# A change to a kernel

A Trainium2 kernel in raw Bass. Each change is traced through the code before it is run; then its result is given, and at the end why.

## The inputs

The reference program's inputs, by name, type and shape:

~~~text
L0_attn_x: float32 [4, 1024, 128]
L0_attn_qkv_w: float32 [384, 128]
L0_attn_temperature: float32 [16, 1, 1]
L0_attn_proj_w: float32 [128, 128]
L0_attn_proj_b: float32 [128]
L0_ffn_weight_q: int8 [128, 128]
L0_ffn_weight_scale: float32 [128]
L0_ffn_bias: float32 [128]
L1_attn_Wq: float32 [128, 128]
L1_attn_Wk: float32 [128, 128]
L1_attn_Wv: float32 [128, 128]
L1_attn_q_gamma: float32 [8]
L1_attn_q_beta: float32 [8]
L1_attn_k_gamma: float32 [8]
L1_attn_k_beta: float32 [8]
L1_attn_Wo: float32 [128, 128]
L1_attn_bo: float32 [128]
L1_ffn_w_gate: int32 [384, 128]
L1_ffn_w_up: int32 [384, 128]
L1_ffn_w_down: int32 [128, 384]
~~~

## The kernel

This version passes the check below. Parts that the changes do not touch are left out, as marked.

~~~python
from contextlib import ExitStack
import numpy as np
import concourse.bass as bass
from concourse import mybir
ALU = mybir.AluOpType
ACT = mybir.ActivationFunctionType
AX = mybir.AxisListType
F32 = mybir.dt.float32
F32R = mybir.dt.float32r
BF16 = mybir.dt.bfloat16
I32 = mybir.dt.int32
I8 = mybir.dt.int8
P = 128
B, S, C = 4, 1024, 128
H, D = 16, 8
GH = 4
GB = H // GH
HR = P // GH
HALF = 512
NH2 = S // HALF
KT = S // P
TC = HALF // P
NCH = B * S // HALF
HID = 384
NJ = HID // P
PARTS = 2
PRODUCTS = PARTS * PARTS
SLOTS = 3
PS = 6
KB = 3
VB = 3
YA = 4
ACC, SIDE = 6, 7
# ... lines 34 to 40 left out
PASSES = [(layer, c // NH2, c % NH2, g) for layer, c in CHUNKS for g in range(GB)]
NP = len(PASSES)
# ... lines 43 to 50 left out
STEPS = []
FIRST, LAST_STEP = [], []
for p_, (layer_, b_, qh_, g_) in enumerate(PASSES):
# ... lines 54 to 58 left out
NS = len(STEPS)
# ... lines 60 to 65 left out
LN_UNITS = [("dve", "ln_stats", 0, 1.3), ("dve", "ln_aggr", 0, 1.2), ("dve", "ln_rs1", 0, 1.0),
            ("dve", "ln_rs2", 0, 1.2), ("dve", "ln_out", 0, 1.0)]
PREP = [("pe", "qkv", t, 0.6) for t in range(TC)] + \
# ... lines 69 to 79 left out
LAST = [("dve", "bias", 0, 0.7), ("pe", "attnT", 0, 0.7), ("pe", "proj", 0, 0.8)] + LN_UNITS + [("pe", "normT", 0, 1.5)] + \
       [("pe", w, j, 0.8) for j in range(NJ) for w in ("gate", "up")] + \
# ... lines 82 to 92 stand in the diff
        at.append(at[-1] + act_time(s) + (0.6 if STEPS[s][6] else 0.0))
    at += [at[-1] + 2.0, at[-1] + 4.0]
    jobs = []
    for c in range(2, NCH):
        after = first_slot(passes_of(0, c // NH2 * NH2 - NH2 - 1)[-1]) + 3 if c >= 2 * NH2 else 0
        jobs.append(dict(name="prep", c=c, after=after, due=first_slot(passes_of(0, c // NH2 * NH2)[0]) - 4))
    for c in range(NCH):
        after = LAST_STEP[passes_of(0, c)[-1]] + 4
        jobs.append(dict(name="mid", c=c, after=after, due=min(first_slot(passes_of(1, c)[0]) - 4, after + 28)))
    for c in range(NCH - 1):
        after = LAST_STEP[passes_of(1, c)[-1]] + 4
        jobs.append(dict(name="last", c=c, after=after, due=min(after + 32, NS)))
    jobs.append(dict(name="consts", c=0, after=3, due=16))
    for j in jobs:
# ... lines 107 to 122 stand in the diff
        done = False
        for p in range(NP):
            if LAST_STEP[p] + 3 == s:
                out[s].append((None, p, "pe", "turn", p))
                dve, lag, done = max(dve, at[s + 1] + 1.0) + 0.7, lag + 0.75, True
        for j in live:
            if done or not started(j):
# ... lines 130 to 135 stand in the diff
            out[s].append((j["name"], j["c"], e, what, k))
            j["n"] += 1
# ... lines 138 to 150 left out
                j["ready"] = dve
    for j in jobs:
# ... lines 153 to 166 stand in the diff
FILL = number_fills()
def slot_of(name, c, what, k):
    for s, items in enumerate(SIDE_ORDER):
# ... lines 170 to 176 stand in the diff
        if p >= GB:
            for c in range(b * NH2, b * NH2 + (NH2 if layer == 0 else qh + 1)):
# ... lines 179 to 184 stand in the diff
check_order()
class Chain:
    def __init__(self, eng, sem):
        self.eng, self.sem, self.n = eng, sem, 0
    def step(self, ins):
        self.n += 1
        ins.then_inc(self.sem, 1)
        return self.n
    def need(self):
        self.eng.wait_ge(self.sem, self.n)
    def link(self, ins):
        self.step(ins)
        self.need()
def bc(ap, shape):
    return ap.to_broadcast(shape)
# ... lines 200 to 203 left out
    ch.link(v.scalar_tensor_tensor(out=t, in0=y, scalar=-0.5, in1=y, op0=ALU.mult, op1=ALU.mult))
    ch.link(v.tensor_tensor(t, t, x, ALU.mult))
    ch.link(v.scalar_tensor_tensor(out=y, in0=t, scalar=1.5, in1=y, op0=ALU.add, op1=ALU.mult))
# ... lines 207 to 210 left out
def program(nc, a, ctx):
    sb = lambda n, s, d: ctx.enter_context(nc.sbuf_tensor(n, s, d))
    sem = lambda n: ctx.enter_context(nc.semaphore(n))
    parts_dram = nc.dram_tensor("parts_scratch", (2, 2, B, GB * P, S), F32, kind="Internal").ap()
    shift_dram = nc.dram_tensor("shift_scratch", (GH * PARTS, HALF), F32, kind="Internal").ap()
    x_all = sb("x_all", [P, NCH, TC, C], F32)
    ya = sb("ya", [P, YA, TC, C], F32)
    v_all = sb("v_all", [P, 2, 2, KT, C], F32)
    w_qkv = sb("w_qkv", [P, 2, 3 * C], F32)
# ... lines 220 to 223 left out
    w_hid = sb("w_hid", [P, 2, HID], F32R)
    w_down = sb("w_down", [P, HID], F32)
    vecs = sb("vecs", [P, 4, C], F32)
    temp = sb("temp", [P, H], F32)
    gb = sb("gb", [P, 2, 2, D], F32)
# ... lines 229 to 231 left out
    ident = sb("ident", [P, P], F32)
    ident_b = sb("ident_b", [P, P], BF16)
    q_st = sb("q_st", [P, KB, HALF], F32R)
    k_st = sb("k_st", [P, KB, S], F32R)
    v_st = sb("v_st", [P, VB, KT, GH, HR], F32)
# ... lines 237 to 241 left out
    future = sb("future", [P, P], F32)
    row_max = sb("row_max", [P, GH, TC], F32)
    shift_parts = sb("shift_parts", [P, 4, GH, PARTS, TC], F32R)
# ... lines 245 to 251 stand in the diff
            "qkv": sb(f"{name}_qkv", [P, TC, 3 * C], F32), "sq": sb(f"{name}_sq", [P, TC, 2 * C], F32),
            "qk": sb(f"{name}_qk", [P, TC, 2 * C], F32), "st": sb(f"{name}_st", [P, 3, TC * 32], F32),
            "part": sb(f"{name}_part", [P, 2, PARTS, HALF], F32R),
        }
    tok = {}
    for name in ("mid", "last"):
        tok[name] = {
            "st": sb(f"{name}_tok", [P, 7, 2 * TC], F32), "bn": sb(f"{name}_bn", [P, TC, 6], F32),
            "y1": sb(f"{name}_y1", [P, TC, C], F32), "y2": sb(f"{name}_y2", [P, TC, C], F32),
            "yT": sb(f"{name}_yT", [P, HALF], F32),
        }
    yTp = sb("yTp", [P, PARTS, HALF], F32R)
    cst = sb("cst", [P, 3, 2 * H], F32)
    yo = sb("yo", [P, TC, C], F32)
    xq = sb("xq", [P, TC, C], BF16)
# ... lines 267 to 272 stand in the diff
    def slot(k):
        q = k % SLOTS
        return ps[:, 2 * q:2 * q + 2, :]
    w_in, late_in = sem("w_in"), sem("late_in")
    pool_consts, flags_made, late_consts = sem("pool_consts"), sem("flags_made"), sem("late_consts")
    rows_in = [sem(f"rows_in{n}") for n in range(KB)]
    more_rows_in = sem("more_rows_in")
    v_in, more_v_in = sem("v_in"), sem("more_v_in")
    scores_ready = sem("scores_ready")
    probs_ready = sem("probs_ready")
    masked = sem("masked")
    sums_ready = sem("sums_ready")
# ... lines 285 to 290 stand in the diff
    qk_ready = named("qk_ready")
    parts_ready = named("parts_ready")
    parts_out = named("parts_out")
    own = {n: sem(f"{n}_own") for n in ("prep", "mid", "last", "turn")}
    xq_ready = sem("xq_ready")
    attn_ready, norm_ready = {n: sem(f"{n}_attn") for n in tok}, {n: sem(f"{n}_norm") for n in tok}
    tanh_ready, out_ready, y_out = sem("tanh_ready"), sem("out_ready"), sem("y_out")
    row_scores, row_read, shift_made = sem("row_scores"), sem("row_read"), sem("shift_made")
    shiftT_ps, shift_copied, shift_own = sem("shiftT_ps"), sem("shift_copied"), sem("shift_own")
# ... lines 300 to 307 stand in the diff
        return b * NH2 + (NH2 if layer == 0 else qh + 1)
    block = ctx.enter_context(nc.Block())
# ... lines 310 to 318 stand in the diff
        def load_rows(p):
            layer, b, qh, g = PASSES[p]
            sp.wait_ge(parts_out[layer_job[layer]], 16 * NOUT * chunks_needed(layer, b, qh))
            if p >= KB:
                sp.wait_ge(scores_ready, 2 * FIRST[p - KB + 1])
# ... lines 324 to 326 left out
        def store_parts(name, c, u):
            sp.wait_ge(parts_ready[name], c * 2 + (2 - u))
            view = parts_dram[layer_job.index(name), u, c // NH2].rearrange("(r y) s -> r y s", y=PRODUCTS)
# ... lines 330 to 355 stand in the diff
                         (w_hid_i[:, 1, :], a["w_up"]),
                         (w_hid_i[:, 2, :].rearrange("p (j c) -> p j c", j=NJ),
                          a["w_down"].rearrange("(j p) c -> p j c", p=P)),
                         (vecs[:, 0, :], a["b_proj"].partition_broadcast(P)),
                         (vecs[:, 1, :], a["s_ffn"].partition_broadcast(P)),
                         (vecs[:, 2, :], a["b_ffn"].partition_broadcast(P)),
# ... lines 362 to 372 stand in the diff
        far_scores = sp.value_load(far_any[0:1, 0:1], min_val=0, max_val=1)
        def shift_rows(p):
            sp.wait_ge(shift_copied, p + 1)
            sp.dma_start(shift_dram.rearrange("r (t q) -> (r t) q", q=P), shiftT[:]).then_inc(shift_out, 16)
            sp.wait_ge(shift_out, p * 16 + 16)
# ... lines 378 to 380 left out
        todo = [(first_slot(p), 0, "shifts", p, None) for p in range(NP)]
# ... lines 382 to 387 left out
        for name in job:
            for c in range(2 if name == "prep" else 0, NCH):
# ... lines 390 to 396 stand in the diff
                if what == "shifts":
                    if shifted:
# ... lines 399 to 412 left out
        for name in job:
            sp.wait_ge(parts_out[name], 16 * NOUT * NCH)
    @block.gpsimd
    def _(pool):
        g_ = nc.gpsimd
        g_.memset(ident[:], 0.0).then_inc(pool_consts, 1)
# ... lines 419 to 435 stand in the diff
                                  .rearrange("p t (h d) -> p t h d", d=D))
        def load_v(p):
            layer, b, qh, g = PASSES[p]
            if p >= VB:
                pool.wait_ge(sums_ready, FIRST[p - VB + 1])
            pool.wait_ge(v_stored[layer_job[layer]], chunks_needed(layer, b, qh))
            copy_v(p, slice(0, keys_of(layer, qh) // P)).then_inc(v_in, 1)
        def mask(s):
            for pr in range(2):
                k = 2 * s + pr
                pool.wait_ge(probs_ready, k + 1)
                block_ = probs[:, k % PS, :, 0:P]
                g_.affine_select(out=block_, in_=block_, compare_op=ALU.is_ge, fill=0.0, base=0,
# ... lines 449 to 462 stand in the diff
        todo = [(s + 1, 0, "mask", s) for s in range(NS) if STEPS[s][4]]
        for p in range(1, NP):
# ... lines 465 to 470 left out
        todo.sort(key=lambda x: x[:2])
        for _, _, what, n in todo:
# ... lines 473 to 478 left out
    @block.scalar
    def _(act):
# ... lines 481 to 486 stand in the diff
                act.wait_ge(side_filled, FILL[None, p - 2, "turn", p - 2] + 1)
            nc.scalar.activation(oT[:, p % 2, :], acc, ACT.Copy).then_inc(sums_copied, 1)
        for s in range(NS):
            p, kt, lo, w, m, first, last = STEPS[s]
# ... lines 491 to 505 left out
            if STEPS[s - 2][6]:
                copy_sums(STEPS[s - 2][0])
# ... lines 508 to 513 stand in the diff
        def turn4(src, dst, idn):
# ... lines 515 to 521 stand in the diff
            if what == "turn":
                pe.wait_ge(sums_copied, k + 1)
                last_ = turn4(lambda t: oT[:, k % 2, t * P:(t + 1) * P], side, ident)
            elif what == "attnT":
                if name == "mid" and c == 0:
                    pe.wait_ge(late_consts, 1)
# ... lines 528 to 538 stand in the diff
                last_ = turn4(lambda t: xq[:, t, :], side_b, ident_b)
            elif what == "ffn":
# ... lines 541 to 555 stand in the diff
                               start=(n == 0), stop=(n == PARTS - 1))
            elif what == "down":
                for j in range(NJ):
                    last_ = mm(side[:, k * P:(k + 1) * P], hT[:, j, k * P:(k + 1) * P],
                               w_down[:, j * P:(j + 1) * P], start=(j == 0), stop=(j == NJ - 1))
            last_.then_inc(side_filled, 1)
# ... lines 562 to 572 stand in the diff
                h = k % 2 * 2 + e
                row = slice(h * HR, (h + 1) * HR)
                last_ = mm(slot(k)[:, e, 0:w], k_st[row, p % KB, kt * P:(kt + 1) * P],
# ... lines 576 to 580 left out
        def sums(s):
# ... lines 582 to 596 left out
            last_.then_inc(sums_ready, 1)
        def shifts(p):
            layer, b, qh, g = PASSES[p]
            k = 2 * FIRST[p]
# ... lines 601 to 607 stand in the diff
                if p * NR + r >= 2:
# ... lines 609 to 611 left out
                for kh in range(-(-keys // HALF)):
                    w = min(HALF, keys - kh * HALF)
                    last_ = mm(ps[:, 2 * (r % 2) + kh, 0:w], q_st[row, p % KB, t * P:(t + 1) * P],
                               k_st[row, p % KB, kh * HALF:kh * HALF + w], start=True, stop=True)
                last_.then_inc(row_scores, 1)
# ... lines 617 to 633 stand in the diff
                for k in (2 * s + 3, 2 * s + 4):
# ... lines 635 to 652 left out
    def _(dve):
        v = nc.vector
        tt, ts, stt = v.tensor_tensor, v.tensor_scalar, v.scalar_tensor_tensor
        chain = {n: Chain(dve, own[n]) for n in own}
# ... lines 657 to 663 stand in the diff
            ch.link(ts(gb[:, :, 0, :], gb[:, :, 0, :], float(D) ** -0.5, None, ALU.mult))
# ... lines 665 to 711 left out
        side_t = side.rearrange("p (t c) -> p t c", t=TC)
        def layernorm(name, what, src, dst):
            ch, s_, bn = chain[name], tok[name]["st"], tok[name]["bn"]
            if what == "ln_stats":
                for t in range(TC):
                    ch.step(v.bn_stats(bn[:, t, :], src[:, t, :]))
                ch.need()
            elif what == "ln_aggr":
                for t in range(TC):
                    ch.step(v.bn_aggr(s_[:, 0, 2 * t:2 * t + 2], bn[:, t, :]))
                ch.need()
                mv = s_[:, 0, :].rearrange("p (t a) -> p t a", a=2)
                ch.link(ts(s_[:, 1, 0:TC], mv[:, :, 1], LN_EPS, None, ALU.add))
            elif what == "ln_rs1":
                rsqrt_begin(v, ch, s_[:, 2, 0:TC], s_[:, 1, 0:TC], s_[:, 3, 0:TC])
                rsqrt_newton(v, ch, s_[:, 2, 0:TC], s_[:, 1, 0:TC], s_[:, 3, 0:TC])
            elif what == "ln_rs2":
                for _ in range(2):
                    rsqrt_newton(v, ch, s_[:, 2, 0:TC], s_[:, 1, 0:TC], s_[:, 3, 0:TC])
            else:
                for t in range(TC):
                    ch.step(ts(dst[:, t, :], src[:, t, :], s_[:, 0, 2 * t:2 * t + 1], s_[:, 2, t:t + 1],
# ... lines 734 to 740 stand in the diff
                by = lambda x: x.rearrange("p t (u c) -> p t u c", c=C)
                per = lambda k: s_[:, k, 0:n].rearrange("p (t u) -> p t u", u=2)
                wide = [P, TC, 2, C]
            else:
                by = lambda x: x.rearrange("p t (h d) -> p t h d", d=D)
                per = lambda k: s_[:, k, 0:n].rearrange("p (t h) -> p t h", t=TC)
                wide = [P, TC, 2 * H, D]
            by_u = lambda x: x.rearrange("p t (u h d) -> p t u h d", u=2, d=D)
            table = lambda k, d: bc(rot[:, k, tiles_of(c), :, d].unsqueeze(3), [P, TC, 2, H, d.stop - d.start])
            if what == "square":
                ch.link(tt(sq[:], qk, qk, ALU.mult))
            elif what == "norms":
                ch.link(v.tensor_reduce(per(0), by(sq[:]), AX.X, ALU.add))
            elif what == "rs1":
                if name == "prep":
                    ch.link(ts(s_[:, 0, 0:n], s_[:, 0, 0:n], 1e-24, None, ALU.max))
                else:
                    ch.link(ts(s_[:, 0, 0:n], s_[:, 0, 0:n], 1.0 / D, LN_EPS, ALU.mult, ALU.add))
                rsqrt_begin(v, ch, s_[:, 1, 0:n], s_[:, 0, 0:n], s_[:, 2, 0:n])
                rsqrt_newton(v, ch, s_[:, 1, 0:n], s_[:, 0, 0:n], s_[:, 2, 0:n])
            elif what == "rs2":
                for _ in range(2):
# ... lines 763 to 768 stand in the diff
                dve.sem_inc(qk_ready[name], 1)
            elif what == "rope0":
                ch.link(tt(by_u(sq[:]), by_u(qk), table(0, slice(0, D)), ALU.mult))
            elif what == "rope1":
                for k in range(2):
                    d = slice(k * (D // 2), (k + 1) * (D // 2))
                    ch.step(tt(by_u(out[:])[:, :, :, :, d], by_u(qk)[:, :, :, :, 1 - k::2], table(1, d), ALU.mult))
                ch.need()
            elif what == "rope2":
# ... lines 778 to 810 stand in the diff
                    ch.link(ts(xs, amax, 1e-6, 1.0 / 127, ALU.max, ALU.mult))
# ... lines 812 to 816 left out
                elif what == "round":
                    ch.link(ts(y2[:], y2[:], -128.0, MAGIC, ALU.max, ALU.add))
                    ch.link(ts(xq[:], y2[:], -MAGIC, None, ALU.add))
                    dve.sem_inc(xq_ready, 1)
                elif what == "ffn_bias":
# ... lines 822 to 828 stand in the diff
            if what == "turn":
# ... lines 830 to 833 left out
                tt(out.rearrange("p t (h d) -> p t h d", d=D), got_[:, :, :, 0:D],
                   bc(rd[:].unsqueeze(3), [P, TC, GH, D]), ALU.mult).then_inc(side_read, 1)
                if g == GB - 1:
# ... lines 837 to 851 stand in the diff
                for t in range(TC):
                    op = stt(out=y2[:, t, :], in0=side_t[:, t, :], scalar=xs[:, t:t + 1], in1=vecs[:, 1, :],
                             op0=ALU.mult, op1=ALU.mult)
                    op.then_inc(side_read, 1) if t == TC - 1 else ch.step(op)
                ch.need()
                got()
# ... lines 858 to 871 stand in the diff
                dve.sem_inc(parts_ready[name], 1)
            elif what == "gate":
                dve.wait_ge(tanh_ready, c * NJ + (k + 1))
                stt(out=th[:], in0=th[:], scalar=1.0, in1=side, op0=ALU.add,
                    op1=ALU.mult).then_inc(side_read, 1)
                got()
            elif what == "up":
# ... lines 879 to 885 stand in the diff
            layer, b, qh, g = PASSES[p]
            ch = shift_chain
            if p == 0:
                dve.wait_ge(pool_consts, POOL_CONSTS + 1)
# ... lines 890 to 901 left out
            tt(shift_parts[:, 0, :, 1, :], m, shift_parts[:, 0, :, 0, :].bitcast(F32),
               ALU.subtract).then_inc(shift_made, 1)
            dve.wait_ge(shiftT_ps, p + 1)
            ch.link(v.tensor_copy(shiftT[:], ps[0:GH * PARTS * TC, 4, 0:P]))
            dve.sem_inc(shift_copied, 1)
        def units(items):
# ... lines 908 to 916 stand in the diff
                units(FIRST_KEYS)
# ... lines 918 to 928 left out
        for n, ch in chain.items():
# ... lines 930 to 968 left out
~~~

## The check

Each version is built for the chip and then run in the instruction-level simulator with its race detector on. The run must end, and the outputs must be finite and agree with the reference within bounds. A version can fail by a data race, a semaphore race, a deadlock, NaN or inf, wrong values, a read of memory that it has not written, or a refusal by the build. The simulator fills memory that was never written with NaN and refuses most reads of bytes that still belong to an earlier tile.

## Change 1, to the kernel above

~~~diff
--- before.py
+++ after.py
@@ -82,11 +82,19 @@
        [("pe", "down", t, 0.3) for t in range(TC)] + \
        [(e, n + "_y" if n == "ln_out" else n, k, t) for e, n, k, t in LN_UNITS]
 CONSTS = [("dve", "weights", 0, 2.0), ("dve", "centre", 0, 2.0), ("dve", "rot", 0, 2.0), ("dve", "rot", 1, 2.0)]
+LAST_END = LAST[:LAST.index(("pe", "gate", 0, 0.8))] + [("pe", "gates", 0, 0.0)] + \
+           [("pe", "downs", 0, 0.0)] + [(e, n + "_y" if n == "ln_out" else n, k, t) for e, n, k, t in LN_UNITS[1:]]
 UNITS = {"prep": PREP, "mid": MID, "last": LAST, "consts": CONSTS}
+def lane(name, c):
+    return "mid" if (name, c) == ("last", NCH - 2) else name
+def norm_number(name, c):
+    return c + 1 if name == "mid" or c < NCH - 2 else NCH + 1 if c == NCH - 2 else NCH - 1
 def act_time(s):
     return 2 * (0.117 + 2 * STEPS[s][3] * 0.00083)
 def pe_time(s):
     return 0.45 + 1.1 * STEPS[s][3] / HALF
+FIRST_KEYS = [("prep", 1, "pe", "qkT", 1), ("prep", 1, "dve", "scale_q", 0), ("prep", 1, "dve", "temp", 0),
+              ("prep", 1, "pe", "qkT", 0)]
 def side_order():
     at = [0.0]
     for s in range(NS):
@@ -107,16 +115,16 @@
         j.update(n=0, ready=0.0)
     jobs.sort(key=lambda j: (j["due"], j["c"]))
     out = [[] for _ in range(NS + 1)]
-    out[0].append(("prep", 1, "pe", "qkT", 1))
-    out[1].append(("prep", 1, "pe", "qkT", 0))
+    out[0] += FIRST_KEYS[:1]
+    out[1] += FIRST_KEYS[1:]
     turns = [LAST_STEP[p] + 3 for p in range(NP)]
     dve, lag, held = at[3], 0.0, 0
     for s in range(2, NS + 1):
         lag = min(max(0.0, lag + (pe_time(s) if s < NS else 1.0) - (at[s + 1] - at[s])), 1.0)
         running = {}
         for j in jobs:
-            if j["n"] < len(UNITS[j["name"]]) and (j["name"] not in running):
-                running[j["name"]] = j
+            if j["n"] < len(UNITS[j["name"]]) and lane(j["name"], j["c"]) not in running:
+                running[lane(j["name"], j["c"])] = j
         live = sorted(running.values(), key=lambda j: (j["due"], j["c"]))
         unit = lambda j: UNITS[j["name"]][j["n"]]
         started = lambda j: j["after"] <= s or (unit(j)[1] == "bias" and j["after"] - 12 <= s)
@@ -130,6 +138,9 @@
                 continue
             e, what, k, cost = unit(j)
             if e != "pe" or j["ready"] > at[s + 1] + 0.8 or s < held or what == "gate" and s + 1 in turns:
+                continue
+            if lane(j["name"], c := j["c"]) == "mid" and j["name"] == "last" and what in ("normT", "gate") and \
+                    any(x["name"] == "last" and x["c"] < c and "down" in [u[1] for u in UNITS["last"][x["n"]:]] for x in jobs):
                 continue
             if lag > 0.8 and j["due"] - s > sum(2.0 if u[0] == "pe" else 0.7 for u in UNITS[j["name"]][j["n"]:]):
                 continue
@@ -153,14 +164,29 @@
         j["left"] = UNITS[j["name"]][j["n"]:]
     return out, jobs
 SIDE_ORDER, JOBS = side_order()
-FIRST_KEYS = [("prep", 1, "pe", "qkT", 1), ("prep", 1, "pe", "qkT", 0)]
-HEAD_ORDER = [("prep", 0, *u[:3]) for u in PREP] + [("prep", 1, *u[:3]) for u in PREP[:-2]]
-END_ORDER = [(j["name"], j["c"], *u[:3]) for j in sorted(JOBS, key=lambda j: j["c"]) for u in j["left"]]
-END_ORDER += [(None, NP - 1, "pe", "turn", NP - 1)] + [("last", NCH - 1, *u[:3]) for u in LAST]
+LEFT = [(j["name"], j["c"], *u[:3]) for j in sorted(JOBS, key=lambda j: j["c"]) for u in j["left"]]
+END = [(None, NP - 1, "pe", "turn", NP - 1)] + [("last", NCH - 1, *u[:3]) for u in LAST_END]
+assert all(x[:2] == ("last", NCH - 2) for x in LEFT), LEFT
+def merged(a, b):
+    def groups(x):
+        out = [[]]
+        for u in x:
+            if u[2] == "pe" or not out[-1]:
+                out.append([])
+            out[-1].append(u)
+        return [g for g in out if g]
+    out, a, b = [], groups(a), groups(b)
+    while a or b:
+        for x in (a, b):
+            if x:
+                out += x.pop(0)
+    return out
+N_END = [x[3] for x in END].index("gates")
+END_ORDER = merged(LEFT, END[:N_END]) + END[N_END:]
 def number_fills():
     out, n = {}, 0
-    for name, c, e, what, k in HEAD_ORDER + [x for items in SIDE_ORDER for x in items] + END_ORDER:
-        if e == "pe":
+    for name, c, e, what, k in [x for items in SIDE_ORDER for x in items] + END_ORDER:
+        if e == "pe" and what not in ("gates", "downs"):
             out[name, c, what, k] = n
             n += 1
     return out
@@ -170,7 +196,7 @@
         for x in items:
             if (x[0], x[1], x[3], x[4]) == (name, c, what, k):
                 return s
-    return -1 if name == "prep" and c < 2 else NS + 1
+    return -1 if name == "prep" and c < 2 else NS + 1 + [(x[0], x[1], x[3], x[4]) for x in END_ORDER].index((name, c, what, k)) / 1000
 def check_order():
     for p, (layer, b, qh, g) in enumerate(PASSES):
         job = ("prep", "mid")[layer]
@@ -179,6 +205,8 @@
                 assert slot_of(job, c, "qkT", 0) < first_slot(p) - 1, (p, c)
         for c in range((b + 2) * NH2, min((b + 3) * NH2, NCH)):
             assert slot_of(job, c, "qkv", TC - 1) > max(FIRST[p - VB + 1], 0) + 3 if p >= VB else True, (p, c)
+    outs = [slot_of("last", c, "ln_out_y", 0) for c in range(NCH)]
+    assert outs == sorted(outs), outs
     for n, (layer, c) in enumerate(CHUNKS[:-YA]):
         turn = slot_of(None, (n + YA) * GB, "turn", (n + YA) * GB)
         assert slot_of(("mid", "last")[layer], c, "attnT", 0) < turn, (layer, c)
@@ -245,7 +273,9 @@
     shiftT = sb("shiftT", [GH * PARTS * TC, P], F32)
     shift_st = sb("shift_st", [P, HALF], F32R)
     ones_st = sb("ones_st", [P, P], F32R)
-    xT = sb("xT", [P, HALF], F32)
+    xT = sb("xT", [P, 2, HALF], F32)
+    warm = sb("warm", [P, HALF], BF16)
+    squares = sb("squares", [P, C], F32)
     job = {}
     for name in ("prep", "mid"):
         job[name] = {
@@ -267,6 +297,7 @@
     xqT = sb("xqT", [P, HALF], BF16)
     hT = sb("hT", [P, NJ, HALF], F32)
     th = sb("th", [P, HALF], F32)
+    th_end = sb("th_end", [P, NJ - 1, HALF], F32)
     ps = ctx.enter_context(nc.psum_tensor("ps", [P, 8, HALF], F32))
     acc, side = ps[:, ACC, :], ps[:, SIDE, :]
     side_b = side.bitcast(BF16)[:, 0:HALF]
@@ -285,6 +316,8 @@
     sums_copied = sem("sums_copied")
     side_filled, side_read = sem("side_filled"), sem("side_read")
     x_in = sem("x_in")
+    warm_ready, head_qkv, norms_ready = sem("warm_ready"), sem("head_qkv"), sem("norms_ready")
+    head_turned, end_filled, h_ready, end_down = sem("head_turned"), sem("end_filled"), sem("h_ready"), sem("end_down")
     named = lambda what: {n: sem(f"{n}_{what}") for n in job}
     qkv_copied = named("qkv_copied")
     v_stored = named("v_stored")
@@ -300,8 +333,11 @@
     shift_out, shift_in = sem("shift_out"), sem("shift_in")
     NOUT = 2 * PARTS
     POOL_CONSTS = 10
-    NLATE = 12 + NCH
+    WARM = 10
+    NLATE = 5 + 12 + NCH
     layer_job = ("prep", "mid")
+    buffers = lambda name, c: job["mid" if (name, c) == ("prep", 1) else name]
+    th_of = lambda j: th[:] if j == 0 else th_end[:, j - 1, :]
     tiles_of = lambda c: slice((c % NH2) * TC, (c % NH2 + 1) * TC)
     ya_of = lambda layer, c: ya[:, CHUNKS.index((layer, c)) % YA]
     def chunks_needed(layer, b, qh):
@@ -310,9 +346,9 @@
     @block.sync
     def _(sp):
         def load_x(c):
-            if c > 0:
-                sp.wait_ge(qkv_copied["prep"], c)
-            sp.dma_start(xT[:], a["xT"][:, c * HALF:(c + 1) * HALF]).then_inc(x_in, 16)
+            if c >= 2:
+                sp.wait_ge(qkv_copied["prep"], c - 1)
+            sp.dma_start(xT[:, c % 2, :], a["xT"][:, c * HALF:(c + 1) * HALF]).then_inc(x_in, 16)
         def rows(p, u, dst, cols, done):
             layer, b, qh, g = PASSES[p]
             sp.dma_start(dst.bitcast(F32), parts_dram[layer, u, b, g * P:(g + 1) * P, cols]).then_inc(done, 16)
@@ -330,26 +366,14 @@
             for p in range(PARTS):
                 y = slice(p, PRODUCTS, PARTS) if u else slice(p * PARTS, (p + 1) * PARTS)
                 sp.dma_start(view[:, y, (c % NH2) * HALF:(c % NH2 + 1) * HALF],
-                             bc(job[name]["part"][:, u, p, :].bitcast(F32).unsqueeze(1), [P, PARTS, HALF])
+                             bc(buffers(name, c)["part"][:, u, p, :].bitcast(F32).unsqueeze(1), [P, PARTS, HALF])
                              ).then_inc(parts_out[name], 16)
         def store_out(c):
             sp.wait_ge(out_ready, c + 1)
             sp.dma_start(a["out"][c * HALF:(c + 1) * HALF, :].rearrange("(t p) c -> p t c", p=P), yo[:]).then_inc(y_out, 16)
         sp.dma_start(w_qkv[:, 0, :], a["w0_qkv"]).then_inc(w_in, 16)
         load_x(0)
-        for dst, src in ((temp[:], a["temp"].partition_broadcast(P)),
-                         (gb[:, 0, 0, :], a["q_gamma"].partition_broadcast(P)),
-                         (gb[:, 0, 1, :], a["k_gamma"].partition_broadcast(P)),
-                         (gb[:, 1, 0, :], a["q_beta"].partition_broadcast(P)),
-                         (gb[:, 1, 1, :], a["k_beta"].partition_broadcast(P))):
-            sp.dma_start(dst, src).then_inc(w_in, 16)
         load_x(1)
-        store_parts("prep", 0, 1)
-        store_parts("prep", 0, 0)
-        sp.wait_ge(parts_out["prep"], 16 * NOUT)
-        rows(0, 1, k_st[:, 0, 0:HALF], slice(0, HALF), rows_in[0])
-        rows(0, 0, q_st[:, 0, :], slice(0, HALF), rows_in[0])
-        load_x(2)
         for dst, src in ((w_qkv[:, 1, :], a["w1_qkv"]),
                          (w_out[:, 0, :], a["w0_proj"]), (w_out[:, 1, :], a["w1_out"]),
                          (w_ffn8[:], a["w0_ffn"]), (w_hid_i[:, 0, :], a["w_gate"]),
@@ -362,11 +386,23 @@
                          (vecs[:, 3, :], a["b_out"].partition_broadcast(P)),
                          (rope[:].rearrange("p t a d -> p t (a d)"), a["rope"].rearrange("(t p) a -> p t a", p=P))):
             sp.dma_start(dst, src).then_inc(late_in, 16)
+        load_x(2)
+        sp.wait_ge(parts_ready["prep"], 1)
+        for y in range(PRODUCTS):
+            sp.dma_start(k_st[y:P:PRODUCTS, 0, 0:HALF].bitcast(F32),
+                         job["prep"]["part"][0:P // PRODUCTS, 1, y % PARTS, :].bitcast(F32)).then_inc(rows_in[0], 16)
+        store_parts("prep", 0, 1)
+        store_parts("prep", 0, 0)
+        sp.wait_ge(parts_ready["prep"], 3)
+        for y in range(PRODUCTS):
+            sp.dma_start(k_st[y:P:PRODUCTS, 0, HALF:S].bitcast(F32),
+                         job["mid"]["part"][0:P // PRODUCTS, 1, y % PARTS, :].bitcast(F32)).then_inc(more_rows_in, 16)
         store_parts("prep", 1, 1)
-        sp.wait_ge(parts_out["prep"], 16 * (NOUT + PARTS))
-        rows(0, 1, k_st[:, 0, HALF:S], slice(HALF, S), more_rows_in)
+        for c in range(2):
+            sp.dma_start(x_all[:, c, :, :], a["x"][c * HALF:(c + 1) * HALF, :]
+                         .rearrange("(t p) c -> p t c", p=P)).then_inc(late_in, 16)
         store_parts("prep", 1, 0)
-        for c in range(NCH):
+        for c in range(2, NCH):
             sp.dma_start(x_all[:, c, :, :], a["x"][c * HALF:(c + 1) * HALF, :]
                          .rearrange("(t p) c -> p t c", p=P)).then_inc(late_in, 16)
         sp.wait_ge(flags_made, 1)
@@ -390,7 +426,7 @@
                 for u in (1, 0):
                     todo.append((slot_of(name, c, "qkT", u) + 1, 1, name, c, u))
         for c in range(NCH):
-            todo.append((slot_of("last", c, "ln_out_y", 0) + 1, 4, "out", c, None))
+            todo.append((slot_of("last", c, "ln_out_y", 0) + (1 if c < NCH - 2 else 0.0005), 4, "out", c, None))
         todo.sort(key=lambda x: x[:2])
         def steps(shifted):
             for _, _, what, n, u in todo:
@@ -419,17 +455,13 @@
         pool.wait_ge(pool_consts, 1)
         g_.affine_select(out=ident[:], in_=ident[:], compare_op=ALU.not_equal, fill=1.0, base=0,
                          pattern=[[-1, P]], channel_multiplier=1).then_inc(pool_consts, 1)
-        g_.memset(future[:], 0.0).then_inc(pool_consts, 1)
         g_.memset(v_st[:, 0], 0.0).then_inc(pool_consts, 1)
-        pool.wait_ge(pool_consts, 4)
-        g_.affine_select(out=future[:], in_=future[:], compare_op=ALU.is_ge, fill=-1e38, base=0,
-                         pattern=[[-1, P]], channel_multiplier=1).then_inc(pool_consts, 1)
+        pool.wait_ge(pool_consts, 3)
         g_.memset(v_st[:, 0, :, :, D:D + 1], 1.0).then_inc(pool_consts, 1)
-        g_.tensor_copy(ident_b[:], ident[:]).then_inc(pool_consts, 1)
         def store_v(name, c):
             pool.wait_ge(qkv_copied[name], c + 1)
             g_.tensor_copy(v_all[:, layer_job.index(name), c // NH2 % 2, tiles_of(c), :],
-                           job[name]["qkv"][:, :, 2 * C:3 * C]).then_inc(v_stored[name], 1)
+                           buffers(name, c)["qkv"][:, :, 2 * C:3 * C]).then_inc(v_stored[name], 1)
         def copy_v(p, t):
             layer, b, qh, g = PASSES[p]
             return g_.tensor_copy(v_st[:, p % VB, t, :, 0:D], v_all[:, layer, b % 2, t, g * GH * D:(g + 1) * GH * D]
@@ -449,14 +481,18 @@
                                  pattern=[[0, 2], [1, P]], channel_multiplier=-1).then_inc(masked, 1)
         store_v("prep", 0)
         pool.wait_ge(v_stored["prep"], 1)
-        pool.wait_ge(pool_consts, 7)
+        pool.wait_ge(pool_consts, 4)
         copy_v(0, slice(0, TC)).then_inc(v_in, 1)
-        g_.memset(v_st[:, 1:VB], 0.0).then_inc(pool_consts, 1)
-        pool.wait_ge(pool_consts, 8)
-        g_.memset(v_st[:, 1:VB, :, :, D:D + 1], 1.0).then_inc(pool_consts, 1)
         store_v("prep", 1)
         pool.wait_ge(v_stored["prep"], 2)
         copy_v(0, slice(TC, KT)).then_inc(more_v_in, 1)
+        g_.memset(v_st[:, 1:VB], 0.0).then_inc(pool_consts, 1)
+        g_.memset(future[:], 0.0).then_inc(pool_consts, 1)
+        pool.wait_ge(pool_consts, 6)
+        g_.memset(v_st[:, 1:VB, :, :, D:D + 1], 1.0).then_inc(pool_consts, 1)
+        g_.affine_select(out=future[:], in_=future[:], compare_op=ALU.is_ge, fill=-1e38, base=0,
+                         pattern=[[-1, P]], channel_multiplier=1).then_inc(pool_consts, 1)
+        g_.tensor_copy(ident_b[:], ident[:]).then_inc(pool_consts, 1)
         pool.wait_ge(pool_consts, 9)
         g_.memset(shift_parts[:].bitcast(F32), 0.0).then_inc(pool_consts, 1)
         g_.memset(ones_st[:].bitcast(F32), 1.0).then_inc(pool_consts, 1)
@@ -481,6 +517,32 @@
         def tanh(c, j):
             act.wait_ge(side_filled, FILL["last", c, "gate", j] + 1)
             nc.scalar.activation(th[:], side, ACT.Tanh, scale=0.5 / 127).then_inc(tanh_ready, 1)
+        def head():
+            for dst, src in ((temp[:], a["temp"].partition_broadcast(P)),
+                             (gb[:, 0, 0, :], a["q_gamma"].partition_broadcast(P)),
+                             (gb[:, 0, 1, :], a["k_gamma"].partition_broadcast(P)),
+                             (gb[:, 1, 0, :], a["q_beta"].partition_broadcast(P)),
+                             (gb[:, 1, 1, :], a["k_beta"].partition_broadcast(P))):
+                act.dma_start(dst, src).then_inc(late_in, 16)
+            done = 0
+            for c in range(2):
+                j = buffers("prep", c)
+                for t in range(TC):
+                    act.wait_ge(head_qkv, c * TC + t + 1)
+                    bank = ps[:, c * TC + t, 0:3 * C]
+                    for u in range(2):
+                        if done:
+                            act.wait_ge(norms_ready, done)
+                        nc.scalar.activation(squares[:], bank[:, u * C:(u + 1) * C], ACT.Square,
+                                             accum_out=j["st"][:, 0, 2 * t + u:2 * t + u + 1]).then_inc(norms_ready, 1)
+                        done += 1
+                    copied = nc.scalar.activation(j["qkv"][:, t, :], bank, ACT.Copy)
+                copied.then_inc(qkv_copied["prep"], 1)
+            act.wait_ge(parts_ready["prep"], 2)
+            for y in range(PRODUCTS):
+                act.dma_start(q_st[y:P:PRODUCTS, 0, :].bitcast(F32),
+                              job["prep"]["part"][0:P // PRODUCTS, 0, y // PARTS, :].bitcast(F32)).then_inc(rows_in[0], 16)
+        head()
         def copy_sums(p):
             act.wait_ge(sums_ready, LAST_STEP[p] + 1)
             if p >= 2:
@@ -508,6 +570,9 @@
         for name, c, e, what, j in END_ORDER:
             if what == "gate":
                 tanh(c, j)
+        for j in range(NJ):
+            act.wait_ge(end_filled, 2 * j + 1)
+            nc.scalar.activation(th_of(j), ps[:, 2 * j, :], ACT.Tanh, scale=0.5 / 127).then_inc(tanh_ready, 1)
     @block.tensor
     def _(pe):
         mm, tp = nc.tensor.matmul, nc.tensor.transpose
@@ -515,7 +580,27 @@
             for t in range(TC):
                 last_ = tp(dst[:, t * P:(t + 1) * P], src(t), idn[:])
             return last_
+        def gates():
+            pe.wait_ge(norm_ready["last"], norm_number("last", NCH - 1))
+            pe.wait_ge(probs_ready, 2 * NS)
+            for j in range(NJ):
+                for u in range(2):
+                    for n in range(PARTS):
+                        last_ = mm(ps[:, 2 * j + u, :], w_hid[:, u, j * P:(j + 1) * P], yTp[:, n, :],
+                                   start=(n == 0), stop=(n == PARTS - 1))
+                    last_.then_inc(end_filled, 1)
+        def downs():
+            pe.wait_ge(h_ready, NJ)
+            for t in range(TC):
+                for j in range(NJ):
+                    last_ = mm(ps[:, t, 0:P], hT[:, j, t * P:(t + 1) * P], w_down[:, j * P:(j + 1) * P],
+                               start=(j == 0), stop=(j == NJ - 1))
+                last_.then_inc(end_down, 1)
         def stage(name, c, what, k):
+            if what == "gates":
+                return gates()
+            if what == "downs":
+                return downs()
             fill = FILL[name, c, what, k]
             if fill:
                 pe.wait_ge(side_read, fill)
@@ -528,11 +613,11 @@
                 pe.wait_ge(attn_ready[name], c + 1)
                 last_ = turn4(lambda t: ya_of(0 if name == "mid" else 1, c)[:, t, :], side, ident)
             elif what == "normT":
-                pe.wait_ge(norm_ready[name], c + 1)
-                last_ = turn4(lambda t: x_all[:, c, t, :] if name == "mid" else tok[name]["y1"][:, t, :], side, ident)
+                pe.wait_ge(norm_ready[lane(name, c)], norm_number(name, c))
+                last_ = turn4(lambda t: x_all[:, c, t, :] if name == "mid" else tok[lane(name, c)]["y1"][:, t, :], side, ident)
             elif what == "proj":
                 for t in range(TC):
-                    last_ = mm(side[:, t * P:(t + 1) * P], tok[name]["yT"][:, t * P:(t + 1) * P],
+                    last_ = mm(side[:, t * P:(t + 1) * P], tok[lane(name, c)]["yT"][:, t * P:(t + 1) * P],
                                w_out[:, 0 if name == "mid" else 1, :], start=True, stop=True)
             elif what == "xqT":
                 pe.wait_ge(xq_ready, c + 1)
@@ -541,15 +626,14 @@
                 for t in range(TC):
                     last_ = mm(side[:, t * P:(t + 1) * P], xqT[:, t * P:(t + 1) * P], w_ffn[:], start=True, stop=True)
             elif what == "qkv":
-                src = xT if name == "prep" else tok[name]["yT"]
+                src = xT[:, c % 2] if name == "prep" else tok[name]["yT"]
                 if name == "prep" and k == 0:
                     pe.wait_ge(x_in, c * 16 + 16)
                 last_ = mm(side[:, 0:3 * C], src[:, k * P:(k + 1) * P], w_qkv[:, 0 if name == "prep" else 1, :],
                            start=True, stop=True)
             elif what == "qkT":
-                if k == 1:
-                    pe.wait_ge(qk_ready[name], c + 1)
-                last_ = turn4(lambda t: job[name]["qk"][:, t, k * C:(k + 1) * C], side, ident)
+                pe.wait_ge(qk_ready[name], 2 * c + 2 - k)
+                last_ = turn4(lambda t: buffers(name, c)["qk"][:, t, k * C:(k + 1) * C], side, ident)
             elif what in ("gate", "up"):
                 for n in range(PARTS):
                     last_ = mm(side, w_hid[:, 0 if what == "gate" else 1, k * P:(k + 1) * P], yTp[:, n, :],
@@ -562,11 +646,11 @@
         def scores(k, shifted):
             p, kt, lo, w, m, first, last = STEPS[k // 2]
             if k % 2 == 0 and first:
-                pe.wait_ge(rows_in[p % KB], 32 * (p // KB + 1))
+                pe.wait_ge(rows_in[p % KB], 32 * (p // KB + 1) + (32 * PRODUCTS - 32 if p % KB == 0 else 0))
                 if shifted:
                     shifts(p)
             if k % 2 == 0 and p == 0 and kt == TC:
-                pe.wait_ge(more_rows_in, 16)
+                pe.wait_ge(more_rows_in, 16 * PRODUCTS)
             if k >= SLOTS:
                 pe.wait_ge(probs_ready, k - SLOTS + 1)
             for e in range(2):
@@ -601,7 +685,7 @@
             if k:
                 pe.wait_ge(probs_ready, k)
             if p == 0:
-                pe.wait_ge(more_rows_in, 16)
+                pe.wait_ge(more_rows_in, 16 * PRODUCTS)
                 pe.wait_ge(pool_consts, POOL_CONSTS + 1)
             for r in range(NR):
                 h, t = divmod(r, TC)
@@ -617,17 +701,29 @@
             pe.wait_ge(shift_made, p + 1)
             tp(ps[:, 4, 0:P], shift_parts[:].bitcast(F32).rearrange("p z h a t -> p (z h a t)"), ident[:]).then_inc(shiftT_ps, 1)
             pe.wait_ge(shift_in, 64 * (p + 1))
+        pe.wait_ge(warm_ready, 1)
+        for n in range(WARM):
+            mm(ps[:, SIDE, :], warm[:, 0:P], warm[:], start=True, stop=True)
+        pe.wait_ge(w_in, 16)
+        for c in range(2):
+            pe.wait_ge(x_in, 16 * (c + 1))
+            for t in range(TC):
+                mm(ps[:, c * TC + t, 0:3 * C], xT[:, c, t * P:(t + 1) * P], w_qkv[:, 0, :],
+                   start=True, stop=True).then_inc(head_qkv, 1)
         pe.wait_ge(pool_consts, 2)
-        pe.wait_ge(w_in, 16 * 6)
-        for name, c, e, what, k in HEAD_ORDER:
-            if e == "pe":
-                stage(name, c, what, k)
+        pe.wait_ge(qkv_copied["prep"], 1)
+        for u in (1, 0):
+            pe.wait_ge(qk_ready["prep"], 2 - u)
+            turn4(lambda t: job["prep"]["qk"][:, t, u * C:(u + 1) * C], ps[:, u, :], ident).then_inc(head_turned, 1)
+        pe.wait_ge(qkv_copied["prep"], 2)
         pe.wait_ge(flags_made, 1)
         far_scores = pe.value_load(far_any[0:1, 0:1], min_val=0, max_val=1)
         def steps(shifted):
             if shifted:
                 for name, c, e, what, k in FIRST_KEYS:
-                    stage(name, c, what, k)
+                    if e == "pe":
+                        stage(name, c, what, k)
+            pe.wait_ge(parts_ready["prep"], 2)
             for k in range(SLOTS):
                 scores(k, shifted)
             for s in range(NS + 1):
@@ -657,7 +753,8 @@
         cc = Chain(dve, sem("consts_own"))
         shift_chain = Chain(dve, shift_own)
         def first_consts():
-            dve.wait_ge(w_in, 16 * 6)
+            v.memset(warm[:], 0.0).then_inc(warm_ready, 1)
+            dve.wait_ge(late_in, 16 * 5)
             ch = cc
             ch.link(v.reciprocal(temp[:], temp[:]))
             ch.link(ts(tfac[:], bc(temp[:].unsqueeze(2), [P, H, D]), 1.0 / D, None, ALU.mult))
@@ -734,7 +831,7 @@
                                ALU.subtract, ALU.mult))
                 ch.need()
         def rows_norm(name, c, what):
-            j, ch = job[name], chain[name]
+            j, ch = buffers(name, c), chain[name]
             qk, sq, out, s_ = j["qkv"][:, :, 0:2 * C], j["sq"], j["qk"], j["st"]
             n = TC * (2 if name == "prep" else 2 * H)
             if name == "prep":
@@ -763,6 +860,14 @@
                     rsqrt_newton(v, ch, s_[:, 1, 0:n], s_[:, 0, 0:n], s_[:, 2, 0:n])
             elif what == "scale":
                 ch.link(tt(by(out[:] if name == "prep" else qk), by(qk), bc(per(1).unsqueeze(3), wide), ALU.mult))
+                if name == "prep":
+                    dve.sem_inc(qk_ready[name], 1)
+            elif what in ("scale_q", "scale_k"):
+                u = 0 if what == "scale_q" else 1
+                ch.link(tt(out[:, :, u * C:(u + 1) * C], qk[:, :, u * C:(u + 1) * C],
+                           bc(per(1)[:, :, u].unsqueeze(2), [P, TC, C]), ALU.mult))
+                if u:
+                    dve.sem_inc(qk_ready[name], 1)
             elif what == "temp":
                 ch.link(tt(out[:, :, 0:C], out[:, :, 0:C],
                            bc(tfac[:].rearrange("p h d -> p (h d)").unsqueeze(1), [P, TC, C]), ALU.mult))
@@ -778,33 +883,34 @@
                 ch.link(tt(out[:], out[:], sq[:], ALU.add))
             else:
                 ch.link(tt(by_u(out[:]), by_u(out[:]), table(2, slice(0, D)), ALU.add))
-                dve.sem_inc(qk_ready[name], 1)
+                dve.sem_inc(qk_ready[name], 2)
         def piece(name, c, what, k):
             if name == "consts":
                 later_consts(what, k)
-            elif what in ("square", "norms", "rs1", "rs2", "scale", "temp", "rope0", "rope1", "rope2", "rope3"):
+            elif what in ("square", "norms", "rs1", "rs2", "scale", "scale_q", "scale_k", "temp", "rope0", "rope1", "rope2", "rope3"):
                 rows_norm(name, c, what)
             else:
-                ch, y1, y2, s_ = chain[name], tok[name]["y1"], tok[name]["y2"], tok[name]["st"]
+                ln = lane(name, c)
+                ch, y1, y2, s_ = chain[ln], tok[ln]["y1"], tok[ln]["y2"], tok[ln]["st"]
                 if what == "bias":
                     if name == "mid" and c == 0:
                         dve.wait_ge(late_in, 16 * NLATE)
                     ch.link(tt(x_all[:, c, :, :], x_all[:, c, :, :],
                                bc(vecs[:, 0 if name == "mid" else 3, :].unsqueeze(1), [P, TC, C]), ALU.add))
                 elif what == "ln_out":
-                    layernorm(name, what, y2, y1)
+                    layernorm(ln, what, y2, y1)
                     if name == "last":
-                        dve.sem_inc(norm_ready[name], 1)
+                        dve.sem_inc(norm_ready[ln], 1)
                 elif what == "ln_out_x":
-                    layernorm(name, what, y2, x_all[:, c])
-                    dve.sem_inc(norm_ready[name], 1)
+                    layernorm(ln, what, y2, x_all[:, c])
+                    dve.sem_inc(norm_ready[ln], 1)
                 elif what == "ln_out_y":
                     if c:
                         dve.wait_ge(y_out, c * 16)
-                    layernorm(name, what, y2, yo)
+                    layernorm(ln, what, y2, yo)
                     dve.sem_inc(out_ready, 1)
                 elif what in ("ln_stats", "ln_aggr", "ln_rs1", "ln_rs2"):
-                    layernorm(name, what, y2, None)
+                    layernorm(ln, what, y2, None)
                 elif what == "amax":
                     amax, xs, rs = s_[:, 4, 0:TC], s_[:, 5, 0:TC], s_[:, 6, 0:TC]
                     ch.link(v.tensor_reduce(amax, y1[:], AX.X, ALU.max, apply_absolute_value=True))
@@ -822,7 +928,25 @@
                     ch.link(tt(y1[:], y1[:], bc(vecs[:, 2, :].unsqueeze(1), [P, TC, C]), ALU.add))
                 elif what == "add":
                     ch.link(tt(y2[:], y2[:], y1[:], ALU.add))
+        def end_gates():
+            for j in range(NJ):
+                dve.wait_ge(tanh_ready, NJ * (NCH - 1) + j + 1)
+                chain["last"].link(stt(out=th_of(j), in0=th_of(j), scalar=1.0, in1=ps[:, 2 * j, :], op0=ALU.add, op1=ALU.mult))
+                dve.wait_ge(end_filled, 2 * j + 2)
+                stt(out=hT[:, j, :], in0=ps[:, 2 * j + 1, :], scalar=0.5 / 127 ** 3, in1=th_of(j), op0=ALU.mult,
+                    op1=ALU.mult).then_inc(h_ready, 1)
+        def end_downs():
+            ch, b = chain["last"], tok["last"]
+            for t in range(TC):
+                dve.wait_ge(end_down, t + 1)
+                ch.link(tt(b["y2"][:, t, :], ps[:, t, 0:P], b["y1"][:, t, :], ALU.add))
+                ch.step(v.bn_stats(b["bn"][:, t, :], b["y2"][:, t, :]))
+            ch.need()
         def read(name, c, what, k):
+            if what == "gates":
+                return end_gates()
+            if what == "downs":
+                return end_downs()
             fill = FILL[name, c, what, k]
             got = lambda: dve.wait_ge(side_read, fill + 1)
             dve.wait_ge(side_filled, fill + 1)
@@ -837,15 +961,15 @@
                     got()
                     dve.sem_inc(attn_ready[("mid", "last")[layer]], 1)
             elif what == "normT" and name == "last":
-                ch = chain[name]
+                ch = chain[lane(name, c)]
                 ch.link(v.tensor_copy(yTp[:, 0, :], side))
                 tt(yTp[:, 1, :], side, yTp[:, 0, :].bitcast(F32), ALU.subtract).then_inc(side_read, 1)
             elif what in ("attnT", "normT"):
-                v.tensor_copy(tok[name]["yT"][:], side).then_inc(side_read, 1)
+                v.tensor_copy(tok[lane(name, c)]["yT"][:], side).then_inc(side_read, 1)
             elif what == "xqT":
                 v.tensor_copy(xqT[:], side_b).then_inc(side_read, 1)
             elif what == "proj":
-                tt(tok[name]["y2"][:], side_t, x_all[:, c, :, :], ALU.add).then_inc(side_read, 1)
+                tt(tok[lane(name, c)]["y2"][:], side_t, x_all[:, c, :, :], ALU.add).then_inc(side_read, 1)
                 got()
             elif what == "ffn":
                 ch, y2, xs = chain[name], tok[name]["y2"], tok[name]["st"][:, 5, 0:TC]
@@ -858,14 +982,21 @@
             elif what == "qkv":
                 if k == 0 and c:
                     dve.wait_ge(v_stored[name], c)
+                if k == 0 and (name, c) == ("mid", 0):
+                    dve.wait_ge(v_stored["prep"], 2)
                 v.tensor_copy(job[name]["qkv"][:, k, :], side[:, 0:3 * C]).then_inc(side_read, 1)
                 if k == TC - 1:
                     got()
                     dve.sem_inc(qkv_copied[name], 1)
             elif what == "qkT":
-                part, ch = job[name]["part"], chain[name]
-                if k == 1 and c:
+                part, ch = buffers(name, c)["part"], chain[name]
+                if k == 1 and c and (name, c) != ("prep", 1):
                     dve.wait_ge(parts_out[name], c * (16 * NOUT))
+                if k == 1 and (name, c) == ("mid", 0):
+                    dve.wait_ge(parts_out["prep"], 2 * (16 * NOUT))
+                    dve.wait_ge(more_rows_in, 16 * PRODUCTS)
+                if k == 1 and (name, c) == ("prep", 2):
+                    dve.wait_ge(rows_in[0], 32 * PRODUCTS)
                 ch.link(v.tensor_copy(part[:, k, 0, :], side))
                 tt(part[:, k, 1, :], side, part[:, k, 0, :].bitcast(F32), ALU.subtract).then_inc(side_read, 1)
                 got()
@@ -879,7 +1010,8 @@
                 stt(out=hT[:, k, :], in0=side, scalar=0.5 / 127 ** 3, in1=th[:], op0=ALU.mult,
                     op1=ALU.mult).then_inc(side_read, 1)
             elif what == "down":
-                tt(tok[name]["y2"][:, k, :], side_t[:, k, :], tok[name]["y1"][:, k, :], ALU.add).then_inc(side_read, 1)
+                b = tok[lane(name, c)]
+                tt(b["y2"][:, k, :], side_t[:, k, :], b["y1"][:, k, :], ALU.add).then_inc(side_read, 1)
                 if k == TC - 1:
                     got()
         def shifts(p):
@@ -908,9 +1040,22 @@
             for name, c, e, what, k in items:
                 read(name, c, what, k) if e == "pe" else piece(name, c, what, k)
         first_consts()
-        units(HEAD_ORDER[:len(PREP)])
         flags()
-        units(HEAD_ORDER[len(PREP):])
+        for c in range(2):
+            dve.wait_ge(norms_ready, 2 * TC * (c + 1))
+            for what in ("rs1", "rs2"):
+                rows_norm("prep", c, what)
+            dve.wait_ge(qkv_copied["prep"], c + 1)
+            rows_norm("prep", c, "scale_k")
+            if c == 0:
+                rows_norm("prep", c, "scale_q")
+                rows_norm("prep", c, "temp")
+                for u in (1, 0):
+                    dve.wait_ge(head_turned, 2 - u)
+                    part = job["prep"]["part"]
+                    chain["prep"].link(v.tensor_copy(part[:, u, 0, :], ps[:, u, :]))
+                    chain["prep"].link(tt(part[:, u, 1, :], ps[:, u, :], part[:, u, 0, :].bitcast(F32), ALU.subtract))
+                    dve.sem_inc(parts_ready["prep"], 1)
         far_scores = dve.value_load(far_any[0:1, 0:1], min_val=0, max_val=1)
         def steps(shifted):
             if shifted:
~~~

### Trace

1. Hunks in order.
 - Constants: LAST_END, `lane`, `norm_number` and a longer FIRST_KEYS.
 - side_order: keyed by `lane`, with a hold on normT/gate. END_ORDER becomes LEFT merged with END, then gates, downs and the last layernorm. Fill numbers skip "gates"/"downs".
 - check_order: fractional end slots and an order check on outputs.
 - Buffers: xT doubled; new warm, squares, th_end; new semaphores; NLATE = 5+12+NCH.
 - SP: x loads 0 and 1 unthrottled, temp/gb loads removed, first rows copied directly from `part`.
 - Pool: constants reordered.
 - ACT: `head()` with five loads, squares and copies; final tanh from banks 0, 2, 4.
 - PE: `gates`, `downs`, warm-up, head qkv in banks 0..7, qkT waits per half.
 - DVE: split scale, lanes, `end_gates`, `end_downs`, a new head.

2. Numbers: B=4, S=1024, HALF=512 give NCH=8. NJ=3, TC=4, PARTS=2, PRODUCTS=4. New SBUF per partition is small: xT 2048 B more, warm 1024, squares 512, th_end 4096. The unseen allocations prevent a total.

3. Pool constants. Increments: ident memset 1, ident select 2, v_st 3, ones column 4, v_st[1:] 5, future 6, ones 7, future select 8, ident_b 9. The waits are 1, 3, 4, 6 and 9. `pool_consts, 6` covers both memsets before they are modified. shift_parts and ones_st bring it to 11 = POOL_CONSTS+1. This agrees with the PE and DVE waits.

4. Head banks. Warm matmuls write bank 7. The qkv matmuls write banks 0..3 (c=0) and 4..7 (c=1), all on PE, where matmuls land in issue order. ACT reads bank c*4+t only after `head_qkv` reaches c*4+t+1, so PE is then in a different bank. Transposes into banks 1 and 0 follow `qkv_copied["prep"], 1`, incremented on the last ACT copy of chunk 0. Could scores overwrite banks 0/1 while DVE reads them? `pe.wait_ge(parts_ready["prep"], 2)` comes after both DVE links. Banks 4..7 are covered by `qkv_copied["prep"], 2`.

5. Norm statistics. ACT accumulates into st[:,0,2t+u], the layout `per(0)` reads as "(t u)". Reuse of `squares` waits on `norms_ready, done`. DVE waits for 8, then 16: all squares of each chunk. qkv is read only after `qkv_copied["prep"], c+1`.

6. Direct row copies. Row 4r+y of k_st takes part r, index y%2, and q_st takes y//2. That matches the slices `slice(p, 4, 2)` and `slice(2p, 2p+2)` of store_parts. rows_in[0] receives 4+4 DMAs = 128. The PE wait for p=0 is 32+96 = 128, and for p=3 it is 64+96 = 160. Both are full counts.

7. x_in: can PE's wait for 16 be met early? load_x(0) and load_x(1) are now both in flight on x_in. The Trainium skill's DMA page states that when two DMAs in flight share a semaphore, the later one's early engine completions can fill the earlier one's count. The removed `sp.wait_ge(qkv_copied["prep"], c)` for c=1 had kept them apart. So the wait for 16 on chunk 0 can pass before all of chunk 0 has landed: a schedule-dependent exposure.

8. late_in: DVE waits for `16 * 5` meaning temp and gb, which ACT loads. SP's 12 loads from `w_qkv[:, 1, :]` onward increment the same semaphore, with no wait ahead of them except the first x loads being issued. Five SP completions could meet 80. ACT issues its five first on its own queue, so timing usually favours them, but no line orders them. This too is possible rather than certain. Total: 5+12+8 = 25 = NLATE.

9. Lanes and norm counts. `lane("last", 6)` is "mid"; every other last chunk is "last". In `piece`, `ln_out` runs `dve.sem_inc(norm_ready[ln], 1)` once per last chunk, and `ln_out_x` increments the mid lane once per mid chunk. Final values: norm_ready["mid"] = 8+1 = 9. norm_ready["last"] = chunks 0..5 plus chunk 7 = 7. `norm_number`: last c=0 gives 1, c=5 gives 6, c=6 gives 9, c=7 gives 7. The normT wait `norm_ready[lane(name, c)], norm_number(name, c)` therefore asks mid for 9 at c=6 and last for 7 at c=7. Both are reachable.

10. `gates()` waits differently: `pe.wait_ge(norm_ready["last"], norm_number("last", NCH - 1 - 1))` in effect, since the printed argument is `NCH - 2`. For c=6 the first test `c < NCH - 2` is 6<6, false; `c == NCH - 2` holds, so the number is NCH+1 = 9. The semaphore named is "last", not `lane("last", 6)`. Can norm_ready["last"] reach 9? LAST_END keeps LAST up to the first gate, so chunk 7 contributes one `ln_out`; the units after downs are renamed `ln_out_y` and increment out_ready. Chunk 6 increments norm_ready["mid"]. The old code's wait of c+1 per chunk confirms one increment per chunk. The maximum is 7.

11. Consequence. PE reaches gates and waits for 9 with the count stuck at 7. ACT then waits on `end_filled, 1`; DVE waits in `end_gates` on `tanh_ready, 3*7+1`; SP waits on out_ready 8 for the last store. `end_filled` is incremented only inside gates. Nothing can break the chain, whatever the schedule.

12. Remaining end code. gates fills banks 2j and 2j+1 in 0..5; DVE reads bank 2j after tanh and 2j+1 after `end_filled, 2j+2`. downs writes banks 0..3 after `h_ready, NJ`, so those reads are finished. These banks are consistent, but none of this is reached.

13. Weighing. Steps 7 and 8 show waits that other increments could meet, depending on DMA timing. Step 10 is certain: a threshold of 9 on a semaphore that ends at 7. The forecast is a hang at the tail of the kernel, with a semaphore race as the main alternative.

Verdict before the run: it deadlocks (chance of passing: 3 in 100).

### Result

The version failed with a semaphore race.

~~~text
SemaphoreRace: PE (I-4590) waits for semaphore $118 x_in >= 16, which can be met by SP (I-53) (incremented it to 16) and also by SP (I-54) (incremented it to 32): on hardware the wait may pass after either.
~~~

## Trying a fix

Step 7 found it: I-53 and I-54, taken as `load_x(0)` and `load_x(1)`, lift `$118 x_in` to 16 and 32 while PE I-4590 waits for 16. One semaphore per `xT` half orders them. The patch also separates step 8's `late_in` loads and replaces step 10's unreachable wait.

~~~diff
--- before.py
+++ after.py
@@ -316,5 +316,6 @@
     sums_copied = sem("sums_copied")
     side_filled, side_read = sem("side_filled"), sem("side_read")
-    x_in = sem("x_in")
+    x_in = [sem(f"x_in{n}") for n in range(2)]
+    small_in = sem("small_in")
     warm_ready, head_qkv, norms_ready = sem("warm_ready"), sem("head_qkv"), sem("norms_ready")
     head_turned, end_filled, h_ready, end_down = sem("head_turned"), sem("end_filled"), sem("h_ready"), sem("end_down")
@@ -335,5 +336,5 @@
     POOL_CONSTS = 10
     WARM = 10
-    NLATE = 5 + 12 + NCH
+    NLATE = 12 + NCH
     layer_job = ("prep", "mid")
     buffers = lambda name, c: job["mid" if (name, c) == ("prep", 1) else name]
@@ -349,5 +350,5 @@
             if c >= 2:
                 sp.wait_ge(qkv_copied["prep"], c - 1)
-            sp.dma_start(xT[:, c % 2, :], a["xT"][:, c * HALF:(c + 1) * HALF]).then_inc(x_in, 16)
+            sp.dma_start(xT[:, c % 2, :], a["xT"][:, c * HALF:(c + 1) * HALF]).then_inc(x_in[c % 2], 16)
         def rows(p, u, dst, cols, done):
             layer, b, qh, g = PASSES[p]
@@ -524,5 +525,5 @@
                              (gb[:, 1, 0, :], a["q_beta"].partition_broadcast(P)),
                              (gb[:, 1, 1, :], a["k_beta"].partition_broadcast(P))):
-                act.dma_start(dst, src).then_inc(late_in, 16)
+                act.dma_start(dst, src).then_inc(small_in, 16)
             done = 0
             for c in range(2):
@@ -582,5 +583,5 @@
             return last_
         def gates():
-            pe.wait_ge(norm_ready["last"], norm_number("last", NCH - 1))
+            pe.wait_ge(side_read, len(FILL))
             pe.wait_ge(probs_ready, 2 * NS)
             for j in range(NJ):
@@ -629,5 +630,5 @@
                 src = xT[:, c % 2] if name == "prep" else tok[name]["yT"]
                 if name == "prep" and k == 0:
-                    pe.wait_ge(x_in, c * 16 + 16)
+                    pe.wait_ge(x_in[c % 2], 16 * (c // 2 + 1))
                 last_ = mm(side[:, 0:3 * C], src[:, k * P:(k + 1) * P], w_qkv[:, 0 if name == "prep" else 1, :],
                            start=True, stop=True)
@@ -707,5 +708,5 @@
         pe.wait_ge(w_in, 16)
         for c in range(2):
-            pe.wait_ge(x_in, 16 * (c + 1))
+            pe.wait_ge(x_in[c], 16)
             for t in range(TC):
                 mm(ps[:, c * TC + t, 0:3 * C], xT[:, c, t * P:(t + 1) * P], w_qkv[:, 0, :],
@@ -755,5 +756,5 @@
         def first_consts():
             v.memset(warm[:], 0.0).then_inc(warm_ready, 1)
-            dve.wait_ge(late_in, 16 * 5)
+            dve.wait_ge(small_in, 16 * 5)
             ch = cc
             ch.link(v.reciprocal(temp[:], temp[:]))
~~~

Each `xT` half is reloaded only after its previous chunk was copied, so each `x_in` wait counts full loads. `small_in` gets exactly 80; `late_in` gets 320. In `gates()`, `side_read` at `len(FILL)` covers the last `th` read and also the last `yTp` write; a norm count would not cover that write. The risks are a left-out use of `x_in` or the old totals, two more semaphores, and some other fault hidden behind the first. Chance of passing: 77 in 100.

The patched version passed the check.

The pass bears out the split of `x_in`, which cures the reported fault; the patched version was not run on a chip. The sentence that one semaphore per `xT` half "orders them" is false: the first two loads stay unordered and may still be in flight together, but each wait now counts only the increments of its own half. The `small_in` and `gates()` hunks were not tested alone. The cause's "step 10's unreachable wait" is false: the replaced line passes `NCH - 1`, so it asked for 7 and was reachable. It did not cover DVE's last `yTp` write, which `side_read` at `len(FILL)` does.

## Why change 1 failed

The rule is in the message: a count that a second increment, ordered after neither the wait nor the increments it counts, can also meet proves nothing about the first load. Before the change, `if c > 0` with `sp.wait_ge(qkv_copied["prep"], c)` kept the loads apart. A chip could be harmed: PE could multiply parts of `xT[:, 0]` that have not landed.

The trace in hindsight. Step 10 went wrong. It says the `gates()` argument "is `NCH - 2`", but the printed line is `pe.wait_ge(norm_ready["last"], norm_number("last", NCH - 1))`. With NCH=8 that is c=7: 7<6 is false and 7==6 is false, so the threshold is NCH-1 = 7. Step 9 had already counted norm_ready["last"] to exactly 7 and had given 7 for c=7. The hang of steps 11 and 13 therefore does not follow, and step 12's closing claim that "none of this is reached" rests on the same slip.

The same line deserved another question. PE's normT stage for chunk 7 already waits for that 7, before DVE writes `yTp` from it, so the wait in `gates()` adds no order for that write. The patched version waits on `side_read` there instead; no run tried that hunk alone.

Step 7 had the real fault, with the right removed line and the right skill rule. Step 13 ranked it below the false certainty.

Step 8 is also sound: five ACT loads and the SP loads shared `late_in`, so 80 had several ways to be met. The message does not name that pair. In the patched version ACT's loads increment `small_in`, and DVE waits on `small_in` for `16 * 5`.

To carry over. When a change removes the wait that kept two DMAs on one semaphore apart, check whether a wait for the first one's count can be met by the second's increments. Before ranking a hang above such a race, recompute its threshold from the exact printed arguments.
